# A change to a kernel

A Trainium2 kernel in Tile for eight cores. Each change is traced through the code before it is run; then its result is given, and at the end why.

## The inputs

From the reference program:

~~~python
kernel_name = 'mk_flamingo_gated_d1_seqx_r8_808dc8'
~~~

The reference program's inputs, by name, type and shape, before any split over the cores:

~~~text
x: bfloat16 [2, 512, 128]
ctx_1024: bfloat16 [2, 32, 128]
g_xattn: bfloat16 [1]
g_ffn: bfloat16 [1]
L0_xattn_Wq: bfloat16 [128, 128]
L0_xattn_bq: bfloat16 [128]
L0_xattn_Wk: bfloat16 [128, 128]
L0_xattn_bk: bfloat16 [128]
L0_xattn_Wv: bfloat16 [128, 128]
L0_xattn_bv: bfloat16 [128]
L0_xattn_Wo: bfloat16 [128, 128]
L0_ffn_Wg: bfloat16 [8, 128]
L0_ffn_W1: bfloat16 [8, 128, 512]
L0_ffn_b1: bfloat16 [8, 512]
L0_ffn_W2: bfloat16 [8, 512, 128]
L0_ffn_b2: bfloat16 [8, 128]
~~~

## The kernel

This version passes the check below.

~~~python
import numpy as np
import ml_dtypes
from concourse import mybir
import concourse.bass as bass
BF = mybir.dt.bfloat16
F32 = mybir.dt.float32
U32 = mybir.dt.uint32
ACT = mybir.ActivationFunctionType
ALU = mybir.AluOpType
AX = mybir.AxisListType
ENG = mybir.EngineType
def input_shard_spec():
    return {
        "x": (("core_a",), ("core_b", "hbm"), None),
        "ctx_1024": (("core_a",), None, None),
    }
def kernel(tc, ins, outs):
    with tc.sbuf_pool(name="sb", bufs=1) as sb, tc.psum_pool(name="ps", bufs=1) as ps:
        body(tc, ins, outs, sb, ps)
def body(tc, ins, outs, sb, ps):
    nc = tc.nc
    out = outs[0]
    x, ctx = ins["x"], ins["ctx_1024"]
    Wq, Wk, Wv, Wo = (ins["L0_xattn_" + n] for n in ("Wq", "Wk", "Wv", "Wo"))
    bq, bk, bv = (ins["L0_xattn_" + n] for n in ("bq", "bk", "bv"))
    Wg, W1, b1, W2, b2 = (ins["L0_ffn_" + n] for n in ("Wg", "W1", "b1", "W2", "b2"))
    V, A, P, T, SY = nc.vector, nc.scalar, nc.gpsimd, nc.tensor, nc.sync
    every = sb.tile([128, 1024], BF, name="every")
    with tc.manual_schedule(engines={ENG.PE, ENG.Activation, ENG.DVE, ENG.Pool, ENG.SP}):
        def S(shape, dt, name):
            return sb.tile(shape, dt, name=name)
        def bank(n, dt, name):
            return ps.tile([128, 512 if dt == F32 else 1024], dt, name=name, offset=2048 * n)
        def mm(o, l, r, start, stop):
            return T.matmul(o, l, r, start=start, stop=stop, skip_group_check=True)
        x_sb = S([128, 128], BF, "x_sb")
        ctx_sb = S([128, 128], BF, "ctx_sb")
        wk_sb, wq_sb, wv_sb, wo_sb = (S([128, 128], BF, n) for n in ("wk_sb", "wq_sb", "wv_sb", "wo_sb"))
        bkc, bqc, bvc = (S([128, 1], BF, n) for n in ("bkc", "bqc", "bvc"))
        gc = S([128, 2], BF, "gc")
        BR = S([128, 512], BF, "BR")
        wg_sb = S([128, 128], BF, "wg_sb")
        b2s = S([128, 128], BF, "b2s")
        w1_sb = S([128, 8, 512], BF, "w1_sb")
        w2_sb = S([128, 8, 4, 128], BF, "w2_sb")
        dummy = S([128, 512], BF, "dummy")
        ident = S([128, 128], BF, "ident")
        mask16 = S([128, 16], BF, "mask16")
        em = S([128, 4, 16], BF, "em")
        Gx = S([128, 128], BF, "Gx")
        eps, one = S([128, 1], F32, "eps"), S([128, 1], F32, "one")
        A.preload_act_table_set("natural_log_exp_and_others")
        V.memset(dummy[:], 0.0)
        V.memset(ident[:], 0.0)
        V.memset(mask16[:], 1.0)
        V.memset(em[:], 1.0)
        V.memset(eps[:], 1e-5)
        V.memset(one[:], 1.0)
        V.memset(ctx_sb[32:64, :], 0.0)
        V.memset(ctx_sb[64:128, :], 0.0)
        V.memset(BR[:], 0.0)
        V.memset(wg_sb[:], 0.0)
        V.memset(b2s[:], 0.0)
        V.memset(Gx[:], 0.0)
        SY.dma_start(out=x_sb[:], in_=x[0])
        SY.dma_start(out=wk_sb[:], in_=Wk[:, :])
        SY.dma_start(out=ctx_sb[0:32, :], in_=ctx[0])
        SY.dma_start(out=wq_sb[:], in_=Wq[:, :])
        SY.dma_start(out=bkc[:], in_=bk[:].unsqueeze(1))
        SY.dma_start(out=bqc[:], in_=bq[:].unsqueeze(1))
        SY.dma_start(out=gc[:, 0:1], in_=ins["g_xattn"][:].unsqueeze(0).to_broadcast([128, 1]))
        SY.dma_start(out=wv_sb[:], in_=Wv[:, :])
        SY.dma_start(out=gc[:, 1:2], in_=ins["g_ffn"][:].unsqueeze(0).to_broadcast([128, 1]))
        SY.dma_start(out=wo_sb[:], in_=Wo[:, :])
        SY.dma_start(out=wg_sb[0:8, :], in_=Wg[:, :])
        SY.dma_start(out=bvc[:], in_=bv[:].unsqueeze(1))
        SY.dma_start(out=BR[0:8, :], in_=b1[:, :])
        for e in range(0, 8, 2):
            SY.dma_start(out=w1_sb[:, e:e + 2, :], in_=W1[e:e + 2].rearrange("e h i -> h e i"))
        SY.dma_start(out=b2s[0:8, :], in_=b2[:, :])
        for e in range(0, 8, 2):
            SY.dma_start(out=w2_sb[:, e:e + 2], in_=W2[e:e + 2].rearrange("e (p c) h -> p e c h", c=4))
        P.affine_select(out=ident[:], in_=ident[:], compare_op=ALU.not_equal, fill=1.0, base=0,
                        pattern=[[-1, 128]], channel_multiplier=1)
        P.affine_select(out=mask16[:], in_=mask16[:], compare_op=ALU.is_ge, fill=0.0, base=0,
                        pattern=[[-8, 16]], channel_multiplier=1)
        P.affine_select(out=mask16[:], in_=mask16[:], compare_op=ALU.is_ge, fill=0.0, base=7,
                        pattern=[[8, 16]], channel_multiplier=-1)
        kmask = S([128, 16, 32], BF, "kmask")
        P.tensor_copy(kmask[:], mask16[:].unsqueeze(2).to_broadcast([128, 16, 32]))
        P.affine_select(out=em[:], in_=em[:], compare_op=ALU.is_ge, fill=0.0, base=0,
                        pattern=[[128, 4], [-32, 16]], channel_multiplier=1)
        P.affine_select(out=em[:], in_=em[:], compare_op=ALU.is_ge, fill=0.0, base=31,
                        pattern=[[-128, 4], [32, 16]], channel_multiplier=-1)
        ef = S([128, 4, 16, 8], BF, "ef")
        for j in range(4):
            P.tensor_copy(ef[:, j], em[:, j].unsqueeze(2).to_broadcast([128, 16, 8]))
        tg = S([128, 2], F32, "tg")
        P.tensor_scalar(tg[:], gc[:], 30.0, None, op0=ALU.min)
        cent = S([128, 128], BF, "cent")
        V.tensor_scalar(cent[:], ident[:], -1.0 / 128, None, op0=ALU.add)
        iota = S([128, 8], F32, "iota")
        P.iota(iota[:], pattern=[[1, 8]], base=0, channel_multiplier=0, allow_small_or_imprecise_dtypes=True)
        wb = bank(7, F32, "wb")
        def warm(k, n=512):
            for _ in range(k):
                mm(wb[:, 0:n], dummy[:, 0:128], dummy[:, 0:n], True, True)
        def sel(r, n):
            return ident[:, r:r + 1].to_broadcast([128, n])
        b1v = BR[:].rearrange("e (p c) -> e p c", c=4)
        hp = {}
        hbank = (5, 6, 7, 2, 3, 0, 4, 1)
        def prefill(e):
            hp[e] = bank(hbank[e], F32, "hp%d" % e)
            for c in range(4):
                mm(hp[e][:, 128 * c:128 * c + 128], b1v[:, :, c], sel(e, 128), c == 0, False)
        warm(4)
        warm(2, 128)
        st1 = S([128, 6], F32, "st1")
        V.bn_stats(st1[:], x_sb[:])
        mv1 = S([128, 2], F32, "mv1")
        V.bn_aggr(mv1[:], st1[:])
        ln1 = S([128, 1], F32, "ln1")
        r1 = S([128, 1], BF, "r1")
        bkf = S([128, 1], F32, "bkf")
        xc = S([128, 128], BF, "xc")
        V.tensor_scalar(xc[:], x_sb[:], mv1[:, 0:1], None, op0=ALU.subtract)
        t0 = bank(0, BF, "t0")
        T.transpose(t0[:, 0:128], wk_sb[:], ident[:])
        warm(1, 128)
        t1 = bank(3, BF, "t1")
        T.transpose(t1[:, 0:128], ctx_sb[:], ident[:])
        wkT = S([128, 128], BF, "wkT")
        A.activation(ln1[:], mv1[:, 1:2], ACT.Ln, bias=eps[:])
        A.copy(wkT[:], t0[:, 0:128])
        A.activation(r1[:], ln1[:], ACT.Exp, scale=-0.5)
        t3 = bank(1, BF, "t3")
        T.transpose(t3[:, 0:128], xc[:], ident[:])
        warm(2, 128)
        t2 = bank(2, BF, "t2")
        T.transpose(t2[:, 0:128], wq_sb[:], ident[:])
        ctxT = S([128, 4, 32], BF, "ctxT")
        V.tensor_copy(ctxT[:], t1[:, 0:32].unsqueeze(1).to_broadcast([128, 4, 32]))
        V.tensor_copy(bkf[:], bkc[:])
        wqT = S([128, 128], BF, "wqT")
        V.tensor_copy(wqT[:], t2[:, 0:128])
        xcT = S([128, 128], BF, "xcT")
        A.copy(xcT[:], t3[:, 0:128])
        kt = bank(0, F32, "kt")
        mm(kt[:, 0:32], wkT[:], ctxT[:, 0], True, True)
        rb = bank(4, F32, "rb")
        mm(rb[:, 0:128], r1[:].to_broadcast([128, 128]), ident[:], True, True)
        warm(3, 128)
        rbs = S([128, 128], F32, "rbs")
        A.copy(rbs[:], rb[:, 0:128])
        ktb = S([128, 32], BF, "ktb")
        V.tensor_scalar(ktb[:], kt[:, 0:32], bkf[:], None, op0=ALU.add)
        q0 = bank(1, F32, "q0")
        mm(q0[:, 0:128], wqT[:], xcT[:], True, True)
        xtp = bank(7, BF, "xtp")
        T.transpose(xtp[:, 0:128], x_sb[:], ident[:])
        t5 = bank(5, BF, "t5")
        T.transpose(t5[:, 0:128], wv_sb[:], ident[:])
        wvT = S([128, 128], BF, "wvT")
        A.copy(wvT[:], t5[:, 0:128])
        KB = S([128, 16, 32], BF, "KB")
        KBf = KB[:].rearrange("p h m -> p (h m)")
        def mask_k(i):
            V.tensor_tensor(KB[:, 8 * i:8 * i + 8], ktb[:].unsqueeze(1).to_broadcast([128, 8, 32]),
                            kmask[:, 8 * i:8 * i + 8], op=ALU.mult)
        mask_k(0)
        qT = S([128, 128], BF, "qT")
        V.tensor_tensor(qT[:], q0[:, 0:128], rbs[:], op=ALU.mult)
        mask_k(1)
        sA, sB = bank(2, F32, "sA"), bank(3, F32, "sB")
        sTA, sTB = bank(0, F32, "sTA"), bank(4, F32, "sTB")
        bqb = bqc[:].to_broadcast([128, 128])
        A.activation(tg[:], tg[:], ACT.Exp, scale=2.0)
        A.activation(tg[:], tg[:], ACT.Ln, bias=one[:])
        A.activation(tg[:], tg[:], ACT.Exp, scale=-1.0)
        P.tensor_scalar(tg[:], tg[:], -2.0, 1.0, op0=ALU.mult, op1=ALU.add)
        hg = S([128, 1], F32, "hg")
        P.tensor_scalar(hg[:], tg[:, 1:2], 0.5, None, op0=ALU.mult)
        nm = S([128, 16], BF, "nm")
        pT = S([128, 512], BF, "pT")
        v4 = bank(6, F32, "v4")
        v4b = S([128, 128], BF, "v4b")
        for i, s in enumerate((sA, sB)):
            mm(s[:, 0:256], bqb, KBf[:, 256 * i:256 * i + 256], True, False)
            mm(s[:, 0:256], qT[:], KBf[:, 256 * i:256 * i + 256], False, True)
            V.tensor_reduce(nm[:, 8 * i:8 * i + 8], s[:, 0:256].rearrange("p (h m) -> p h m", h=8), AX.X, ALU.max,
                            negate=True)
        mm(v4[:, 0:128], ctxT[:].rearrange("p j m -> p (j m)"), wvT[:], True, True)
        A.copy(v4b[:], v4[:, 0:128])
        VB = S([128, 4, 128], BF, "VB")
        V.tensor_tensor(VB[:], v4b[:].unsqueeze(1).to_broadcast([128, 4, 128]),
                        ef[:].rearrange("p j h d -> p j (h d)"), op=ALU.mult)
        for i, s in enumerate((sTA, sTB)):
            for j in range(2):
                k = 256 * i + 128 * j
                mm(s[:, 128 * j:128 * j + 128], KBf[:, k:k + 128], bqb, j == 0, False)
                mm(s[:, 128 * j:128 * j + 128], KBf[:, k:k + 128], qT[:], False, False)
            for h in range(8):
                p = 32 * (h % 4)
                T.matmul(s[p:p + 32, 128 * (h // 4):128 * (h // 4) + 128],
                         nm[:, 8 * i + h:8 * i + h + 1].to_broadcast([128, 32]), ident[:], start=False, stop=True,
                         tile_position=(0, p), skip_group_check=True)
            A.activation(pT[:, 256 * i:256 * i + 256], s[:, 0:256], ACT.Exp, scale=8 ** -0.5)
        T.transpose(xtp[:, 128:256], wg_sb[:], ident[:])
        xT = S([128, 128], BF, "xT")
        A.copy(xT[:], xtp[:, 0:128])
        wgT = S([128, 8], BF, "wgT")
        V.tensor_copy(wgT[:], xtp[:, 128:136])
        wop = bank(5, F32, "wop")
        cw = S([128, 8], BF, "cw")
        mm(wop[:, 0:128], wo_sb[:], cent[:], True, False)
        mm(wop[:, 128:256], wo_sb[:], ident[:], False, False)
        mm(v4[:, 256:264], cent[:], wgT[:], False, True)
        V.tensor_copy(cw[:], v4[:, 256:264])
        x2c, x2r = bank(0, F32, "x2c"), bank(1, F32, "x2r")
        V.memset(x2c[:, 128:129], (128 * 1e-5) ** 0.5)
        woT = S([128, 264], BF, "woT")
        V.tensor_scalar(woT[:, 0:256], wop[:, 0:256], tg[:, 0:1], None, op0=ALU.mult)
        smp, otp = bank(2, F32, "smp"), bank(3, F32, "otp")
        for i in range(2):
            for j in (2 * i, 2 * i + 1):
                mm(smp[:, 0:128], ef[:, j].rearrange("p h d -> p (h d)"), pT[:, 128 * j:128 * j + 128], j == 0, j == 3)
            for j in (2 * i, 2 * i + 1):
                mm(otp[:, 0:128], VB[:, j], pT[:, 128 * j:128 * j + 128], j == 0, j == 3)
        lsm = S([128, 128], F32, "lsm")
        A.activation(lsm[:], smp[:, 0:128], ACT.Ln)
        rsm = S([128, 128], F32, "rsm")
        A.activation(rsm[:], lsm[:], ACT.Exp, scale=-1.0)
        mm(v4[:, 264:272], wo_sb[:], cw[:], False, True)
        V.tensor_scalar(woT[:, 256:264], v4[:, 264:272], tg[:, 0:1], None, op0=ALU.mult)
        bvb = bvc[:].to_broadcast([128, 128])
        x2t = x2r[:, 256:384]
        mm(x2c[:, 0:128], xT[:], cent[:], True, False)
        mm(x2r[:, 0:128], xT[:], ident[:], True, False)
        mm(x2r[:, 128:136], xT[:], cw[:], False, False)
        mm(x2t, cent[:], xT[:], False, False)
        mm(x2c[:, 0:128], bvb, woT[:, 0:128], False, False)
        mm(x2t, woT[:, 0:128], bvb, False, False)
        prefill(6)
        mm(x2r[:, 0:136], bvb, woT[:, 128:264], False, False)
        prefill(1)
        oT = S([128, 128], BF, "oT")
        V.tensor_tensor(oT[:], otp[:, 0:128], rsm[:], op=ALU.mult)
        mm(x2c[:, 0:128], oT[:], woT[:, 0:128], False, True)
        mm(x2r[:, 0:136], oT[:], woT[:, 128:264], False, False)
        mm(x2t, woT[:, 0:128], oT[:], False, True)
        sq = S([128, 129], F32, "sq")
        ss = S([128, 1], F32, "ss")
        A.activation(sq[:], x2c[:, 0:129], ACT.Square, accum_out=ss[:])
        lg = S([128, 8], F32, "lg")
        V.tensor_copy(lg[:], x2r[:, 128:136])
        x2ts = S([128, 128], F32, "x2ts")
        V.tensor_copy(x2ts[:], x2t)
        top = S([128, 8], F32, "top")
        V.max(top[:], lg[:])
        x2s = S([128, 128], F32, "x2s")
        V.tensor_copy(x2s[:], x2r[:, 0:128])
        ln2 = S([128, 1], F32, "ln2")
        r2 = S([128, 1], BF, "r2")
        A.activation(ln2[:], ss[:], ACT.Ln, scale=1.0 / 128)
        A.activation(r2[:], ln2[:], ACT.Exp, scale=-0.5)
        r2f = S([128, 1], F32, "r2f")
        A.activation(r2f[:], ln2[:], ACT.Exp, scale=-0.5)
        A.preload_act_table_set("gelu_and_others")
        prefill(2)
        prefill(0)
        mm(x2r[:, 384:512], r2[:].to_broadcast([128, 128]), ident[:], False, True)
        prefill(3)
        prefill(4)
        prefill(5)
        idx = S([128, 8], U32, "idx")
        V.max_index(idx[:], top[:], lg[:])
        idf = S([128, 2], F32, "idf")
        V.tensor_copy(idf[:], idx[:, 0:2])
        xmT = S([128, 128], BF, "xmT")
        V.tensor_tensor(xmT[:], x2r[:, 384:512], x2ts[:], op=ALU.mult)
        dl, dr = S([128, 1], F32, "dl"), S([128, 1], F32, "dr")
        V.tensor_scalar(dl[:], top[:, 0:1], top[:, 1:2], -0.5, op0=ALU.subtract, op1=ALU.mult)
        V.tensor_scalar(dr[:], dl[:], r2f[:], None, op0=ALU.mult)
        m1, md, ms, G0, G = (S([128, 8], F32, n) for n in ("m1", "md", "ms", "G0", "G"))
        V.tensor_scalar(m1[:], iota[:], idf[:, 0:1], None, op0=ALU.is_equal)
        V.scalar_tensor_tensor(md[:], iota[:], idf[:, 1:2], m1[:], op0=ALU.is_equal, op1=ALU.subtract)
        V.scalar_tensor_tensor(ms[:], iota[:], idf[:, 1:2], m1[:], op0=ALU.is_equal, op1=ALU.add)
        th = S([128, 1], F32, "th")
        A.activation(th[:], dr[:], ACT.Tanh)
        V.scalar_tensor_tensor(G0[:], md[:], th[:], ms[:], op0=ALU.mult, op1=ALU.add)
        V.tensor_scalar(Gx[:, 0:8], G0[:], hg[:], None, op0=ALU.mult)
        V.tensor_scalar(G[:], G0[:], hg[:], None, op0=ALU.mult)
        xmp = bank(1, BF, "xmp")
        hT = {}
        def up(e):
            w1v = w1_sb[:, e, :].rearrange("k (p c) -> k p c", c=4)
            for c in range(4):
                mm(hp[e][:, 128 * c:128 * c + 128], w1v[:, :, c], xmT[:], False, c == 3)
            hT[e] = S([128, 512], BF, "hT%d" % e)
            A.activation(hT[e][:], hp[e][:], ACT.Gelu)
        acc = [x2s, None]
        mine = S([128, 128], BF, "mine")
        def down(e):
            o = ob[e][:, 0:128]
            for c in range(4):
                mm(o, hT[e][:, 128 * c:128 * c + 128], w2_sb[:, e, c], c == 0, c == 3)
        def gate(e):
            i = 1 if e in (5, 7) else 0
            na = S([128, 128], F32, "acc%d" % e)
            o, g = ob[e][:, 0:128], G[:, e:e + 1]
            if e == 5:
                V.tensor_scalar(na[:], o, g, None, op0=ALU.mult)
            else:
                V.scalar_tensor_tensor(na[:], o, g, acc[i][:], op0=ALU.mult, op1=ALU.add)
            acc[i] = na
            if e == 7:
                V.tensor_tensor(mine[:], acc[0][:], acc[1][:], op=ALU.add)
        ob = {}
        def exp(e):
            ob[e] = bank(hbank[e if e < 7 else 0], F32, "o%d" % e)
            down(e)
            gate(e)
        up(0)
        up(1)
        up(2)
        up(3)
        T.transpose(xmp[:, 128:256], Gx[:], ident[:])
        GT = S([128, 128], BF, "GT")
        V.tensor_copy(GT[:], xmp[:, 128:256])
        exp(0)
        up(4)
        ob[1] = bank(hbank[1], F32, "o1")
        down(1)
        mm(ob[1][:, 128:256], GT[:], b2s[:], False, True)
        gate(1)
        accb = S([128, 128], F32, "accb")
        V.tensor_tensor(accb[:], ob[1][:, 128:256], acc[0][:], op=ALU.add)
        acc[0] = accb
        up(5)
        exp(2)
        up(6)
        prefill(7)
        exp(3)
        up(7)
        for e in range(4, 8):
            exp(e)
    with tc.collective(replica_groups=[list(range(8))], shared_outs=[every[:]], sems=1) as cc:
        (recv,) = cc.sems
        n = cc.remote_dma_broadcast_einops(every[:], mine[:], remote_sem=recv,
                                           repeat="R (a b) f -> S (R a) (b f)", sizes={"b": 8})
        cc.wait_inc(recv, n, acquire=[every[:]])
    of = out[:, :, :].flatten().rearrange("(p f) -> p f", p=128)
    nc.sync.dma_start(out=of, in_=every[:])
~~~

## The check

Each version is built for the chip and then run in the instruction-level simulator with its race detector on. The run must end, and the outputs must be finite and agree with the reference within bounds. A version can fail by a data race, a semaphore race, a deadlock, NaN or inf, wrong values, a read of memory that it has not written, or a refusal by the build. The simulator fills memory that was never written with NaN and refuses most reads of bytes that still belong to an earlier tile. Tile gives a tile its slot at its first write; tiles of one tag take their slots in the order in which the code first writes them, while other ready work may be reordered; a deadlock over slots is found when the kernel is built.

## Change 1, to the kernel above

~~~diff
--- before.py
+++ after.py
@@ -122,7 +122,6 @@
         V.bn_aggr(mv1[:], st1[:])
         ln1 = S([128, 1], F32, "ln1")
         r1 = S([128, 1], BF, "r1")
-        bkf = S([128, 1], F32, "bkf")
         xc = S([128, 128], BF, "xc")
         V.tensor_scalar(xc[:], x_sb[:], mv1[:, 0:1], None, op0=ALU.subtract)
         t0 = bank(0, BF, "t0")
@@ -141,7 +140,6 @@
         T.transpose(t2[:, 0:128], wq_sb[:], ident[:])
         ctxT = S([128, 4, 32], BF, "ctxT")
         V.tensor_copy(ctxT[:], t1[:, 0:32].unsqueeze(1).to_broadcast([128, 4, 32]))
-        V.tensor_copy(bkf[:], bkc[:])
         wqT = S([128, 128], BF, "wqT")
         V.tensor_copy(wqT[:], t2[:, 0:128])
         xcT = S([128, 128], BF, "xcT")
@@ -151,18 +149,15 @@
         rb = bank(4, F32, "rb")
         mm(rb[:, 0:128], r1[:].to_broadcast([128, 128]), ident[:], True, True)
         warm(3, 128)
+        ktb = S([128, 32], BF, "ktb")
+        A.activation(ktb[:], kt[:, 0:32], ACT.Identity, bias=bkc[:])
         rbs = S([128, 128], F32, "rbs")
         A.copy(rbs[:], rb[:, 0:128])
-        ktb = S([128, 32], BF, "ktb")
-        V.tensor_scalar(ktb[:], kt[:, 0:32], bkf[:], None, op0=ALU.add)
         q0 = bank(1, F32, "q0")
         mm(q0[:, 0:128], wqT[:], xcT[:], True, True)
+        warm(3, 128)
         xtp = bank(7, BF, "xtp")
         T.transpose(xtp[:, 0:128], x_sb[:], ident[:])
-        t5 = bank(5, BF, "t5")
-        T.transpose(t5[:, 0:128], wv_sb[:], ident[:])
-        wvT = S([128, 128], BF, "wvT")
-        A.copy(wvT[:], t5[:, 0:128])
         KB = S([128, 16, 32], BF, "KB")
         KBf = KB[:].rearrange("p h m -> p (h m)")
         def mask_k(i):
@@ -175,12 +170,6 @@
         sA, sB = bank(2, F32, "sA"), bank(3, F32, "sB")
         sTA, sTB = bank(0, F32, "sTA"), bank(4, F32, "sTB")
         bqb = bqc[:].to_broadcast([128, 128])
-        A.activation(tg[:], tg[:], ACT.Exp, scale=2.0)
-        A.activation(tg[:], tg[:], ACT.Ln, bias=one[:])
-        A.activation(tg[:], tg[:], ACT.Exp, scale=-1.0)
-        P.tensor_scalar(tg[:], tg[:], -2.0, 1.0, op0=ALU.mult, op1=ALU.add)
-        hg = S([128, 1], F32, "hg")
-        P.tensor_scalar(hg[:], tg[:, 1:2], 0.5, None, op0=ALU.mult)
         nm = S([128, 16], BF, "nm")
         pT = S([128, 512], BF, "pT")
         v4 = bank(6, F32, "v4")
@@ -190,22 +179,34 @@
             mm(s[:, 0:256], qT[:], KBf[:, 256 * i:256 * i + 256], False, True)
             V.tensor_reduce(nm[:, 8 * i:8 * i + 8], s[:, 0:256].rearrange("p (h m) -> p h m", h=8), AX.X, ALU.max,
                             negate=True)
-        mm(v4[:, 0:128], ctxT[:].rearrange("p j m -> p (j m)"), wvT[:], True, True)
-        A.copy(v4b[:], v4[:, 0:128])
+        t5 = bank(5, BF, "t5")
+        wvT = S([128, 128], BF, "wvT")
         VB = S([128, 4, 128], BF, "VB")
-        V.tensor_tensor(VB[:], v4b[:].unsqueeze(1).to_broadcast([128, 4, 128]),
-                        ef[:].rearrange("p j h d -> p j (h d)"), op=ALU.mult)
         for i, s in enumerate((sTA, sTB)):
             for j in range(2):
                 k = 256 * i + 128 * j
                 mm(s[:, 128 * j:128 * j + 128], KBf[:, k:k + 128], bqb, j == 0, False)
                 mm(s[:, 128 * j:128 * j + 128], KBf[:, k:k + 128], qT[:], False, False)
+            if i == 0:
+                T.transpose(t5[:, 0:128], wv_sb[:], ident[:])
+                A.copy(wvT[:], t5[:, 0:128])
+                A.activation(tg[:], tg[:], ACT.Exp, scale=2.0)
+                A.activation(tg[:], tg[:], ACT.Ln, bias=one[:])
             for h in range(8):
                 p = 32 * (h % 4)
                 T.matmul(s[p:p + 32, 128 * (h // 4):128 * (h // 4) + 128],
                          nm[:, 8 * i + h:8 * i + h + 1].to_broadcast([128, 32]), ident[:], start=False, stop=True,
                          tile_position=(0, p), skip_group_check=True)
+            if i == 0:
+                mm(v4[:, 0:128], ctxT[:].rearrange("p j m -> p (j m)"), wvT[:], True, True)
+                A.copy(v4b[:], v4[:, 0:128])
+                V.tensor_tensor(VB[:], v4b[:].unsqueeze(1).to_broadcast([128, 4, 128]),
+                                ef[:].rearrange("p j h d -> p j (h d)"), op=ALU.mult)
             A.activation(pT[:, 256 * i:256 * i + 256], s[:, 0:256], ACT.Exp, scale=8 ** -0.5)
+        A.activation(tg[:], tg[:], ACT.Exp, scale=-1.0)
+        P.tensor_scalar(tg[:], tg[:], -2.0, 1.0, op0=ALU.mult, op1=ALU.add)
+        hg = S([128, 1], F32, "hg")
+        P.tensor_scalar(hg[:], tg[:, 1:2], 0.5, None, op0=ALU.mult)
         T.transpose(xtp[:, 128:256], wg_sb[:], ident[:])
         xT = S([128, 128], BF, "xT")
         A.copy(xT[:], xtp[:, 0:128])
~~~

### Trace

1. The diff, hunk by hunk.
 - a. The tile `bkf` [128,1] F32 and its copy `V.tensor_copy(bkf[:], bkc[:])` go.
 - b. `ktb` moves from VectorE to ScalarE, as `A.activation(ktb[:], kt[:, 0:32], ACT.Identity, bias=bkc[:])`, ahead of the `rbs` copy; bank 0 is read.
 - c. `warm(3, 128)` is added after the `q0` matmul; bank 7, tile `wb`.
 - d. `t5` (bank 5) and `wvT` move down into the `i == 0` trip of the `sTA`/`sTB` loop.
 - e. The `tg` chain splits: Exp and Ln go into that trip; the last Exp, the Pool affine and `hg` follow the loop.
 - f. The `v4` matmul (bank 6), `v4b` and `VB` move behind the eight head matmuls of trip 0.

2. Hunk a. Does anything still read `bkf`? Its only reader was the removed `V.tensor_scalar(ktb..., bkf[:], ...)`. No other line names it, so no undefined name remains.

3. Hunk b, the operands. ScalarE reads `kt` in PSUM, fp32, and writes bf16 to SBUF, so the PSUM write-dtype rule is not involved. The bias is a [128,1] SBUF operand of bf16, where the other biases (`eps`, `one`) are F32. Is bf16 legal? The Trainium skill's page on activation tables says per-partition pointers for bias and scale, and bf16 or fp32 operands, work; it does not name the bias dtype by itself. VectorE pointer scalars are stated at any dtype, but that concerns another engine. No printed line requires fp32. A small doubt stays about the builder.

4. Hunk b, the function. The active set is `natural_log_exp_and_others`. Is Identity in it? The Trainium skill, under ScalarE table sets, says that relu, copy, identity and abs are filler in every set. No wrong table and no extra switch follow. The value is 1.0·kt + bk, the sum that VectorE formed before, computed in fp32 and rounded to bf16.

5. Hunk b, who writes the bytes. `bkc` is written by `SY.dma_start(out=bkc[:], ...)`, earlier in the code and under the same name. `kt[:, 0:32]` is written by the matmul of `wkT` and `ctxT`, columns 0 to 31, with start. The read covers exactly those columns. Tile derives the waits from the accesses, as `manual_schedule` does not remove its dependency tracking in any printed line: the base has no semaphore in the body either.

6. Hunk b, queue order. ScalarE now runs: `ln1`, `wkT`, `r1`, `xcT`, `ktb`, `rbs`. Could `ktb` wait on something behind it? It needs `kt`, which needs `wkT` (ahead on ScalarE) and `ctxT` (VectorE, from `t1`). The PE order before `kt` is t0, t1, t3, t2; t3 needs `xc`, made by VectorE before `ctxT`. Nothing points forward. `rbs` needs `rb`, which needs `r1`, ahead as well. VectorE then runs `wqT`, `mask_k(0)` after `ktb`, `qT` after `q0` and `rbs`, and `mask_k(1)`. `q0` needs `wqT` and `xcT`, both earlier. No cycle.

7. Hunk c. Would `wb` be used after its bank passes to `xtp`? The order on PE is `warm(3,128)`, `q0`, `warm(3,128)`, then the first write of `xtp`. No `warm` call comes later. `xtp = bank(7, ...)` is created after the last warm, so bank 7 passes once from `wb` to `xtp`. `dummy` was zeroed by memset. The warm matmuls use start and stop, and are PE writes alone, in program order.

8. Hunk d, bank 5. Who holds it? No tile before `t5` uses it. `t5` is written by the transpose in trip 0 and read by `A.copy(wvT[:], t5[:, 0:128])`. Next comes `wop` in bank 5, after the loop, then `hp[0]`. The order t5, wop, hp0 is the same as before. The transpose writes bf16 into a bf16 tile, 128 columns, even and unit step. `wv_sb` and `ident` are long written.

9. Hunk d, the open accumulation. The transpose stands between the `sTA` matmuls (bank 0) and the head matmuls that add with start False. Does it clear bank 0's bits? The Trainium skill's PSUM page confines the zero region to the bank that holds the output; that is bank 5, so bank 0 keeps its bits. The `v4` matmul with start clears bank 6 only, after the heads. Trip 1 uses bank 4, untouched by both.

10. Trip 0 by hand. PE: k=0, start True on columns 0:128, then an add; k=128, start False onto columns 128:256 whose bits the first start cleared, then an add. Transpose `t5`. Heads h=0..7, p=0,32,64,96 twice, with nm columns 0..7. Then `v4`, needing `wvT`. ScalarE: `wvT`, tg Exp, tg Ln, `v4b`, pT[0:256]. `v4b` waits for `v4`, which waits for `wvT` ahead on ScalarE and for the heads, which wait for `nm` from VectorE. The VectorE reductions for i=0 and i=1 come before `VB`, and the matmuls into `sA` and `sB` precede this loop on PE. No cycle. Trip 1: k=256 and 384, heads with nm 8..15, `sTB`, pT[256:512]; both `if` blocks are skipped.

11. Hunk f, later uses of bank 6. `mm(v4[:, 256:264], cent[:], wgT[:], False, True)` relies on cleared bits; the `v4` matmul with start still comes earlier. It writes while `v4b` may read columns 0:128 of that bank; Tile serializes same-bank accesses of two engines in a tensor, so this closes. `VB` is first read by `mm(otp..., VB[:, j], ...)`, well after its write. `v4b` and `ef` are written before it; `ef` comes from Pool, which depends on nothing in the loop.

12. Hunk e. `tg` starts as the Pool min of `gc`; then Exp(2·tg), Ln(1+·), Exp(−·), and the Pool affine −2·tg+1: the same four steps in the same order, giving tanh. With tg at most 30, exp(60) is finite. The final Exp stands after the loop on ScalarE, before `xT`. The first reader outside is `V.tensor_scalar(woT[:, 0:256], ..., tg[:, 0:1], ...)`, after the Pool affine in the code. `hg` is assigned in the body before `Gx` uses it. Pool's queue holds nothing later that VectorE needs earlier. All of it stands before `preload_act_table_set("gelu_and_others")`.

13. Weighing. The riskiest new access is the ScalarE read of `kt` with the bf16 bias; its order closes through the `kt` matmul and the `bkc` DMA, while the bias dtype rests on the tables page without an explicit word. The moved banks 5, 6 and 7 each pass on in code order, and no queue waits backwards. The forecast is a pass, with a refusal over the bias dtype as the remaining risk.

Verdict before the run: it passes the check (chance of passing: 88 in 100).

### Result

The version passed the check.

## Why change 1 passed

A near version deadlocked:

~~~text
concourse.bass_interp.DeadlockException: Deadlock detected!
Tile xtp_229 (needed by I-230, InstMatmult from kernel.py::159) is waiting for a slot of tag 'offset=14336 bytes=2048 bufs=1 align_bytes=32' of pool 'ps' (bufs=1); all of that tag's slots are held by wb_180.
If the tiles on a line above must be live at the same time, raise bufs= for their tag or give some of them another tag.
If tiles on the same bytes must be live at the same time, give one of them other bytes, for example with offset= or a larger ring window.
Core 0, ins I-231, InstMatmult from kernel.py::35 deadlocked waiting for instruction I-230, InstMatmult from kernel.py::159 to start in instruction I-231
[cut]
~~~

From that version to this one:

~~~diff
--- before.py
+++ after.py
@@ -156,7 +156,7 @@
         q0 = bank(1, F32, "q0")
         mm(q0[:, 0:128], wqT[:], xcT[:], True, True)
+        warm(3, 128)
         xtp = bank(7, BF, "xtp")
         T.transpose(xtp[:, 0:128], x_sb[:], ident[:])
-        warm(3, 128)
         KB = S([128, 16, 32], BF, "KB")
         KBf = KB[:].rearrange("p h m -> p (h m)")
~~~

The place that could most easily break is bank 7, which passes from `wb` to `xtp`. Both are tiles at the same offset in a pool with `bufs=1`, so `xtp` gets its slot at its first write only once every access of `wb` is done. The added `warm(3, 128)` writes `wb[:, 0:n]`. In this version it stands directly before `xtp = bank(7, BF, "xtp")` and the `T.transpose(xtp[:, 0:128], x_sb[:], ident[:])`, so the last `wb` matmul precedes the first `xtp` write on the TensorE queue.

In the near version the same `warm(3, 128)` followed that transpose. The message says `xtp_229`, needed by I-230, waits for a slot held by `wb_180`, and that I-231 waits for I-230 to start. I-231 is a matmul from the `T.matmul` line inside `mm`; the first call of `mm` after the transpose in the near version is in the late `warm(3, 128)`, so I-231 is the first of its matmuls. The release of `wb` thus needed matmuls queued behind the very transpose that needed the slot: a cycle on one in-order queue. The deciding rule comes from the message together with the stated check that a tile gets its slot at its first write.

The moved `t5` and `v4` work keeps its bank order: `t5` then `wop` then `hp[0]` in bank 5.

The trace in hindsight. The forecast was right. Step 7 decided it: the last warm matmul precedes the first `xtp` write, and the near version's deadlock confirms that this order matters. Step 7 is incomplete rather than false: it names one handover, while `hp[2]` takes bank 7 later, after `xtp`'s reads by `xT` and `wgT`.

Step 8's "The order t5, wop, hp0 is the same as before" holds: `hbank[0]` is 5 and no other tile of bank 5 comes between. Step 12's "all of it stands before" the gelu preload holds too. Step 5 is false in one remark, that the base has no semaphore in the body: the collective at the end of `body` takes `sems=1` and calls `cc.wait_inc(recv, n, ...)`. The engine code above it names none, so the conclusion of the step stands. 

The pass settles the doubt of step 3: the builder and simulator accept the bf16 `bias=bkc[:]`; the chip was not run.

To carry over. When matmuls are added, inside a `manual_schedule` that orders TensorE, on a scratch PSUM tile whose bank a later tile takes with one slot, check that the last write to the scratch tile comes before the first write of the next tile on the TensorE queue.
